# A change to a kernel

A Trainium2 kernel in Tile for eight cores. Each change is traced through the code before it is run; then its result is given, and at the end why.

## The inputs

From the reference program:

~~~python
kernel_name = 'mk_prb_d1_jaxref_r8_84eb24'
~~~

The reference program's inputs, by name, type and shape, before any split over the cores:

~~~text
L0_attn_hidden_states: bfloat16 [2, 1024, 256]
L0_attn_basis_q: bfloat16 [64, 256]
L0_attn_phase_q: bfloat16 [256, 64]
L0_attn_amp_q: bfloat16 [256, 64]
L0_attn_basis_k: bfloat16 [64, 256]
L0_attn_phase_k: bfloat16 [256, 64]
L0_attn_amp_k: bfloat16 [256, 64]
L0_attn_basis_v: bfloat16 [64, 256]
L0_attn_phase_v: bfloat16 [256, 64]
L0_attn_amp_v: bfloat16 [256, 64]
L0_attn_basis_o: bfloat16 [64, 256]
L0_attn_phase_o: bfloat16 [256, 64]
L0_attn_amp_o: bfloat16 [256, 64]
L0_ffn_w_norm: bfloat16 [256]
L0_ffn_w_router: bfloat16 [256, 32]
L0_ffn_w_gate: bfloat16 [32, 256, 176]
L0_ffn_w_up: bfloat16 [32, 256, 176]
L0_ffn_w_down: bfloat16 [32, 176, 256]
L0_ffn_sw_gate: bfloat16 [256, 704]
L0_ffn_sw_up: bfloat16 [256, 704]
L0_ffn_sw_down: bfloat16 [704, 256]
L0_ffn_w_shared_gate: bfloat16 [256, 1]
~~~

## The kernel

This version passes the check below.

~~~python
import numpy as np
import concourse.bass as bass
import concourse.tile as tile
from concourse import mybir
F32 = mybir.dt.float32
BF = mybir.dt.bfloat16
I32 = mybir.dt.int32
U32 = mybir.dt.uint32
ACT = mybir.ActivationFunctionType
ALU = mybir.AluOpType
AX = mybir.AxisListType
ET = mybir.EngineType
PSUM = bass.MemoryType.PSUM
DRAM = bass.MemoryType.DRAM
MAGIC = 12582912.0
H = 256
MAT = "qkvo"
def input_shard_spec():
    ep = ("core_a", "core_b", "hbm")
    return {
        "L0_ffn_w_gate": (ep, None, None),
        "L0_ffn_w_up": (ep, None, None),
        "L0_ffn_w_down": (ep, None, None),
    }
def _layout(parts):
    offs, n = {}, 0
    for name, w in parts:
        offs[name] = (n, w)
        n += w
    return offs, n
CB, NCB = _layout([("ident", 128), ("nident", 128), ("tris", 128), ("ones", 128), ("iota32", 32), ("iota16", 16), ("iota8", 8), ("tok", 32)])
CF, NCF = _layout([("mE", 64), ("mHi", 128), ("Esel", 4),
                   ("gE", 32), ("krow", 1), ("hm", 2)])
def _consts():
    p = np.arange(128)
    cb = np.zeros((128, NCB), np.float32)
    cf = np.zeros((128, NCF), np.float32)
    def put(a, lay, name, v):
        o, w = lay[name]
        a[:, o:o + w] = v
    put(cb, CB, "ident", np.eye(128))
    put(cb, CB, "nident", -np.eye(128))
    put(cb, CB, "tris", (p[:, None] < p[None, :]).astype(np.float32))
    put(cb, CB, "ones", 1.0)
    put(cb, CB, "iota32", np.arange(32)[None, :])
    put(cb, CB, "iota16", np.arange(16)[None, :])
    put(cb, CB, "iota8", np.arange(8)[None, :])
    cj = np.arange(16)
    put(cb, CB, "tok", np.concatenate([(cj % 2)[None, :] + 2 * p[:, None], (cj // 2 * 256)[None, :] + 0 * p[:, None]], 1))
    e_of, hi_of = p // 16, p % 16
    col = np.arange(64)
    put(cf, CF, "mE", (e_of[:, None] == col[None, :] % 32 // 8).astype(np.float32))
    col = np.arange(128)
    put(cf, CF, "mHi", (hi_of[:, None] == col[None, :] // 8).astype(np.float32))
    put(cf, CF, "Esel", (e_of[:, None] == np.arange(4)[None, :]).astype(np.float32))
    e = np.arange(32)
    put(cf, CF, "gE", (e // 4 * 512 + e % 4)[None, :])
    put(cf, CF, "krow", (p % 32 == 16).astype(np.float32)[:, None])
    put(cf, CF, "hm", 0.25 * (p[:, None] // 32 % 2 == np.arange(2)[None, :]))
    return cb, cf
def kernel(tc, ins, outs):
    nc = tc.nc
    I = {k.replace("L0_ffn_", "").replace("L0_attn_", ""): v for k, v in ins.items()}
    out = outs[0]
    pid = nc.partition_id()
    cb_np, cf_np = _consts()
    import ml_dtypes
    cb_d = nc.inline_tensor(cb_np.astype(ml_dtypes.bfloat16), name="own_cb")
    cf_d = nc.inline_tensor(cf_np, name="own_cf")
    groups = [list(range(8))]
    xflat = I["hidden_states"].rearrange("b s h -> (b s) h")
    with (
        tc.tile_pool(name="w", bufs=1) as wp,
        tc.tile_pool(name="d", bufs=1, space=DRAM) as dp,
        tc.tile_pool(name="psS", bufs=2, space=PSUM) as psS,
        tc.tile_pool(name="psT", bufs=2, space=PSUM) as psT,
        tc.tile_pool(name="psV", bufs=1, space=PSUM) as psV,
        tc.tile_pool(name="psM", bufs=1, space=PSUM) as psM,
        tc.tile_pool(name="work", bufs=2) as wk,
        tc.manual_schedule(engines={ET.PE, ET.DVE, ET.Activation, ET.Pool}),
    ):
        def T(shape, dt, name):
            return wp.tile(shape, dt, name=name)
        xb = T([128, 4, 2, H], BF, "xb")
        ph = T([128, 4, 2, 64], BF, "ph")
        am = T([128, 4, 2, 64], BF, "am")
        bas = T([64, 4, H], BF, "bas")
        cb = T([128, NCB], BF, "cb")
        cf = T([128, NCF], F32, "cf")
        wn = T([128, 2], BF, "wn")
        wr = T([128, 2, 33], BF, "wr")
        swg = T([128, 2, 704], BF, "swg")
        swu = T([128, 2, 704], BF, "swu")
        swd = T([128, 6, H], BF, "swd")
        wg = T([128, 4, 2, 176], BF, "wg")
        wu = T([128, 4, 2, 176], BF, "wu")
        wd = T([88, 4, 2, H], BF, "wd")
        def ld_ph(eng, i):
            eng.dma_start(out=ph[:, i], in_=I[f"phase_{MAT[i]}"].rearrange("(a p) h -> p a h", p=128))
        def ld_am(eng, i):
            eng.dma_start(out=am[:, i], in_=I[f"amp_{MAT[i]}"].rearrange("(a p) h -> p a h", p=128))
        def ld_bas(eng, i):
            eng.dma_start(out=bas[:, i], in_=I[f"basis_{MAT[i]}"][:, :])
        dmy = T([128, 1], F32, "dmy")
        wt = T([64, 2, 16, 32], BF, "wt")
        Va = T([128, 8, 16, 17], BF, "Va")
        Mz = T([128, 2, 4, 2, 128], BF, "Mz")
        mh = T([128, 10], F32, "mh")
        zz = T([128, 512], BF, "zz")
        nc.vector.memset(zz[:], 0.0)
        nc.vector.memset(dmy[:], 0.0)
        nc.vector.memset(mh[:], -0.5)
        nc.vector.memset(wt[:], 0.0)
        nc.vector.memset(Va[:, :, :, 16:17], 1.0)
        nc.vector.memset(Mz[:], 0.0)
        ld_ph(nc.scalar, 1)
        ld_ph(nc.scalar, 0)
        nc.scalar.dma_start(out=cb[:], in_=cb_d[:, :])
        ld_bas(nc.scalar, 1)
        ld_bas(nc.scalar, 0)
        nc.scalar.activation(out=dmy[:], in_=dmy[:], func=ACT.Sin)
        base = (pid // 4) * 1024
        for i in range(4):
            row = base + ((pid + i) % 4) * 256
            nc.sync.dma_start(
                out=xb[:, i], in_=xflat[bass.ds(row, 256), :].rearrange("(p j) h -> p j h", j=2))
        ld_am(nc.gpsimd, 1)
        ld_am(nc.gpsimd, 0)
        nc.gpsimd.dma_start(out=cf[:], in_=cf_d[:, :])
        nc.gpsimd.dma_start(out=wn[:], in_=I["w_norm"].rearrange("(a p) -> p a", p=128))
        nc.gpsimd.dma_start(out=wr[:, :, 0:32], in_=I["w_router"].rearrange("(a p) e -> p a e", p=128))
        nc.gpsimd.dma_start(out=wr[:, :, 32:33], in_=I["w_shared_gate"].rearrange("(a p) e -> p a e", p=128))
        ld_ph(nc.sync, 2)
        ld_ph(nc.sync, 3)
        ld_am(nc.sync, 2)
        ld_am(nc.sync, 3)
        ld_bas(nc.sync, 2)
        ld_bas(nc.sync, 3)
        for e in range(4):
            nc.sync.dma_start(out=wg[:, e], in_=I["w_gate"][e].rearrange("(a p) f -> p a f", p=128))
            nc.sync.dma_start(out=wu[:, e], in_=I["w_up"][e].rearrange("(a p) f -> p a f", p=128))
            nc.sync.dma_start(out=wd[:, e], in_=I["w_down"][e].rearrange("(f p) h -> p f h", p=88))
        nc.sync.dma_start(out=swg[:], in_=I["sw_gate"].rearrange("(a p) f -> p a f", p=128))
        nc.sync.dma_start(out=swu[:], in_=I["sw_up"].rearrange("(a p) f -> p a f", p=128))
        nc.sync.dma_start(out=swd[:, 0:5], in_=I["sw_down"][0:640].rearrange("(a p) h -> p a h", p=128))
        nc.sync.dma_start(out=swd[:64, 5], in_=I["sw_down"][640:704])
        def C(name, n=128):
            lay, t = (CB, cb) if name in CB else (CF, cf)
            o, w = lay[name]
            return t[:n, o:o + w]
        def pM(name):
            return psM.tile([128, 512], F32, tag="M", name=name)
        def pT(name):
            return psT.tile([128, 512], F32, tag="T", name=name)
        def pS(name):
            return psS.tile([128, 1024], F32, tag="S", name=name)
        y = T([128, 512], F32, "y")
        kk = T([128, 512], F32, "kk")
        sn = T([128, 512], F32, "sn")
        W = T([128, 4, 2, 64], BF, "W")
        def cos_a(i2, eng):
            c = slice(i2 * 256, i2 * 256 + 256)
            src = ph[:, 2 * i2:2 * i2 + 2].rearrange("p a b c -> p (a b c)")
            eng.tensor_scalar(out=y[:, c], in0=src, scalar1=float(1 / (2 * np.pi)), scalar2=0.25,
                              op0=ALU.mult, op1=ALU.add)
            eng.tensor_scalar(out=kk[:, c], in0=y[:, c], scalar1=MAGIC, scalar2=-MAGIC, op0=ALU.add, op1=ALU.add)
            eng.tensor_tensor(out=y[:, c], in0=y[:, c], in1=kk[:, c], op=ALU.subtract)
        def cos_s(i2):
            c = slice(i2 * 256, i2 * 256 + 256)
            nc.scalar.activation(out=sn[:, c], in_=y[:, c], func=ACT.Sin, scale=6.283185)
        def exp_table():
            nc.scalar.activation(out=dmy[:], in_=dmy[:], func=ACT.Exp)
        def cos_b(i2, eng):
            c = slice(i2 * 256, i2 * 256 + 256)
            eng.tensor_tensor(out=W[:, 2 * i2:2 * i2 + 2].rearrange("p a b c -> p (a b c)"), in0=sn[:, c],
                              in1=am[:, 2 * i2:2 * i2 + 2].rearrange("p a b c -> p (a b c)"), op=ALU.mult)
        st = T([128, 8, 6], F32, "st")
        mv = T([128, 8, 2], F32, "mv")
        nmr = T([128, 8], F32, "nmr")
        def xstats(i):
            for t in (2 * i, 2 * i + 1):
                nc.vector.bn_stats(out=st[:, t], in_=xb[:, t // 2, t % 2])
            for t in (2 * i, 2 * i + 1):
                nc.vector.bn_aggr(out=mv[:, t], in_=st[:, t])
        vv = T([128, 10], F32, "vv")
        rr_ = T([128, 10], F32, "rr_")
        rstd = rr_[:, 2:10]
        s_own = rr_[:, 0:2]
        def xrstd(i):
            c = slice(2 * i, 2 * i + 2)
            e = slice(2 + 2 * i, 4 + 2 * i)
            nc.vector.tensor_scalar(out=vv[:, e], in0=mv[:, c, 1], scalar1=1e-5, scalar2=None, op0=ALU.add)
            nc.gpsimd.tensor_tensor(out=rr_[:, e], in0=vv[:, e], in1=mh[:, e], op=ALU.pow)
        def x2scale():
            nc.vector.tensor_scalar(out=vv[:, 0:2], in0=mv[:, 0:2, 1], scalar1=1.0 + 1e-6, scalar2=1e-11,
                                    op0=ALU.mult, op1=ALU.add)
            nc.gpsimd.tensor_tensor(out=rr_[:, 0:2], in0=vv[:, 0:2], in1=mh[:, 0:2], op=ALU.pow)
        xn = T([128, 8, H], BF, "xn")
        xnT = T([128, 2, 1024], BF, "xnT")
        def xnorm(i, ts=(0, 1)):
            for t in ts:
                t += 2 * i
                nc.vector.tensor_scalar(out=xn[:, t], in0=xb[:, t // 2, t % 2], scalar1=mv[:, t, 0:1],
                                        scalar2=rstd[:, t:t + 1], op0=ALU.subtract, op1=ALU.mult)
        def xnorm_act(i):
            c = slice(2 * i, 2 * i + 2)
            nc.vector.scalar_tensor_tensor(out=nmr[:, c], in0=mv[:, c, 0], scalar=-1.0, in1=rstd[:, c],
                                           op0=ALU.mult, op1=ALU.mult)
            for t in (2 * i, 2 * i + 1):
                nc.scalar.activation(out=xn[:, t], in_=xb[:, t // 2, t % 2], func=ACT.Identity,
                                     scale=rstd[:, t:t + 1], bias=nmr[:, t:t + 1])
        def xtr(i, eng):
            ps = pT("psx")
            psb = ps[:, 0:256].bitcast(BF).rearrange("p (a t q) -> p a t q", a=2, t=2)
            for a in range(2):
                for t in range(2):
                    nc.tensor.transpose(psb[:, a, t], xn[:, 2 * i + t, a * 128:(a + 1) * 128], C("ident"))
            o = xnT[:, :, i * 256:(i + 1) * 256].rearrange("p a (t q) -> p a t q", t=2)
            if eng == "v":
                nc.vector.tensor_copy(out=o, in_=psb)
            else:
                nc.scalar.copy(o, psb)
        MTg = T([128, 4, 2, 2, 128], BF, "MTg")
        MTvo = T([128, 2, 2, H], BF, "MTvo")
        wt2 = T([64, 2, H], BF, "wt2")
        def w_tr(i2):
            ps = pM("psw")
            psb = ps[:64, 0:256].bitcast(BF)
            for m in range(2):
                for a in range(2):
                    nc.tensor.transpose(psb[:, m * 256 + a * 128:m * 256 + (a + 1) * 128], W[:, 2 * i2 + m, a], C("ident"))
            if i2 == 0:
                nc.scalar.copy(wt[:, :, :, 0:16], psb.rearrange("p (m h d) -> p m h d", m=2, d=16))
            else:
                nc.scalar.copy(wt2[:].rearrange("p m h -> p (m h)"), psb)
        def mt_g(g, ps):
            for m in range(2):
                for a in range(2):
                    c = (2 * m + a) * 128
                    nc.tensor.matmul(ps[:, c:c + 128], lhsT=bas[:, m, a * 128:(a + 1) * 128],
                                     rhs=wt[:, m, 4 * g:4 * g + 4].rearrange("p h d -> p (h d)"), start=True, stop=True)
            nc.scalar.copy(MTg[:, g].rearrange("p m a c -> p (m a c)"), ps[:, 0:512])
        def mt_vo(m, ps):
            for a in range(2):
                nc.tensor.matmul(ps[:, a * 256:(a + 1) * 256], lhsT=bas[:, 2 + m, a * 128:(a + 1) * 128],
                                 rhs=wt2[:, m], start=True, stop=True)
            nc.scalar.copy(MTvo[:, m].rearrange("p a c -> p (a c)"), ps[:, 0:512])
        KT = T([128, 4, 1024], BF, "KT")
        QTm = T([128, 4, 2, 256], BF, "QTm")
        QAm = T([128, 4, 2, 256], BF, "QAm")
        def kproj(g, hf, ps, eng):
            for a in range(2):
                nc.tensor.matmul(ps[:, 0:512], lhsT=MTg[:, g, 1, a], rhs=xnT[:, a, hf * 512:(hf + 1) * 512],
                                 start=(a == 0), stop=(a == 1))
            o = KT[:, g, hf * 512:(hf + 1) * 512]
            if eng == "vs":
                nc.vector.tensor_scalar(out=o[:, 0:256], in0=ps[:, 0:256], scalar1=C("krow"), scalar2=None, op0=ALU.add)
                nc.scalar.activation(out=o[:, 256:512], in_=ps[:, 256:512], func=ACT.Identity, bias=C("krow"))
            elif eng == "v":
                nc.vector.tensor_scalar(out=o, in0=ps[:, 0:512], scalar1=C("krow"), scalar2=None, op0=ALU.add)
            else:
                nc.scalar.activation(out=o, in_=ps[:, 0:512], func=ACT.Identity, bias=C("krow"))
        def qproj(g, ps):
            for a in range(2):
                nc.tensor.matmul(ps[:, 0:256], lhsT=MTg[:, g, 0, a], rhs=xnT[:, a, 0:256], start=(a == 0), stop=(a == 1))
            R["psq"] = ps
            q_ev(g, 0)
            if g > 0:
                q_ev(g, 1)
        def q_ev(g, sl):
            nc.scalar.activation(out=QTm[:, g, sl], in_=R["psq"][:, 0:256], func=ACT.Copy, scale=C("hm")[:, sl:sl + 1])
        def vproj(t2, ps):
            for t in range(2):
                kt = 2 * t2 + t
                for a in range(2):
                    nc.tensor.matmul(ps[:, t * 256:(t + 1) * 256], lhsT=xnT[:, a, kt * 128:(kt + 1) * 128],
                                     rhs=MTvo[:, 0, a], start=(a == 0), stop=(a == 1))
            nc.scalar.copy(Va[:, 2 * t2:2 * t2 + 2, :, 0:16], ps[:, 0:512].rearrange("p (t h d) -> p t h d", t=2, d=16))
        R = {}
        def warm(n):
            if "warm" not in R:
                R["warm"] = psV.tile([128, 512], F32, tag="V", name="warm")
            for _ in range(n):
                nc.tensor.matmul(R["warm"][:], lhsT=zz[:, 0:128], rhs=zz[:], start=True, stop=True)
        def prologue():
            warm(12)
            cos_a(0, nc.vector)
            cos_s(0)
            xstats(0)
            xrstd(0)
            cos_b(0, nc.vector)
            w_tr(0)
            warm(3)
            xstats(1)
            xrstd(1)
            mt_g(0, pM("psm0"))
            warm(1)
            xnorm(0)
            xtr(0, "s")
            warm(2)
            xstats(2)
            xrstd(2)
            xnorm_act(1)
            rt_xT()
            warm(3)
            xstats(3)
            xrstd(3)
            x2scale()
            rt_pool()
            xtr(1, "s")
            warm(2)
            xnorm(2)
            xnorm(3)
            xtr(2, "v")
            kproj(0, 0, pS("psk"), "s")
            xtr(3, "v")
            qproj(0, pM("psq"))
            cos_a(1, nc.vector)
            cos_s(1)
            cos_b(1, nc.gpsimd)
            warm(1)
            kproj(0, 1, pS("psk"), "vs")
            q_ev(0, 1)
            rt_mm()
        xs = T([128, 2, H], BF, "xs")
        xT = T([128, 2, 256], BF, "xT")
        x2T = T([128, 2, 256], BF, "x2T")
        wnf = T([128, 2], F32, "wnf")
        wrf = T([128, 2, 33], F32, "wrf")
        whl = T([128, 2, 2, 33], BF, "whl")
        csum = T([128, 33], F32, "csum")
        nmean = T([128, 2], F32, "nmean")
        lg = T([128, 2, 33], F32, "lg")
        m8 = T([128, 2, 8], F32, "m8")
        i8 = T([128, 2, 8], U32, "i8")
        idxf = T([128, 2, 4], BF, "idxf")
        eq = T([128, 2, 4, 32], BF, "eq")
        mk = T([128, 2, 32], BF, "mk")
        mk2 = T([128, 2, 2, 32], BF, "mk2")
        amask = T([128, 8, 2, 32], BF, "amask")
        def rt_pool():
            nc.gpsimd.tensor_scalar(out=nmean[:], in0=mv[:, 0:2, 0], scalar1=-1.0, scalar2=None, op0=ALU.mult)
            nc.gpsimd.tensor_copy(out=wnf[:], in_=wn[:])
            for a in range(2):
                nc.gpsimd.tensor_scalar(out=wrf[:, a], in0=wr[:, a], scalar1=wnf[:, a:a + 1], scalar2=None, op0=ALU.mult)
            nc.gpsimd.tensor_copy(out=whl[:, 0], in_=wrf[:])
            nc.gpsimd.tensor_tensor(out=whl[:, 1], in0=wrf[:], in1=whl[:, 0], op=ALU.subtract)
        def rt_xT():
            ps = pT("psxT")
            psb = ps[:, 0:256].bitcast(BF).rearrange("p (a t q) -> p a t q", a=2, t=2)
            for a in range(2):
                for t in range(2):
                    nc.tensor.transpose(psb[:, a, t], xb[:, 0, t, a * 128:(a + 1) * 128], C("ident"))
            nc.scalar.copy(xT[:].rearrange("p a (t q) -> p a t q", t=2), psb)
        def rt_mm():
            ps = pM("psr")
            R["ps"] = ps
            k = 0
            for a in range(2):
                for hl in range(2):
                    nc.tensor.matmul(ps[:, 0:33], lhsT=C("ones"), rhs=whl[:, hl, a], start=(k == 0), stop=(k == 3))
                    k += 1
            for j in range(2):
                k = 0
                for a in range(2):
                    for hl in range(2):
                        nc.tensor.matmul(ps[:, 64 + j * 33:97 + j * 33], lhsT=xT[:, a, j * 128:(j + 1) * 128],
                                         rhs=whl[:, hl, a], start=(k == 0), stop=(k == 3))
                        k += 1
            nc.scalar.copy(csum[:], ps[:, 0:33])
        def rt_top(k):
            ps = R["ps"]
            J = range(2)
            if k == 0:
                for j in J:
                    nc.vector.scalar_tensor_tensor(out=lg[:, j], in0=csum[:], scalar=nmean[:, j:j + 1],
                                                   in1=ps[:, 64 + j * 33:97 + j * 33], op0=ALU.mult, op1=ALU.add)
                for j in J:
                    nc.vector.max(out=m8[:, j], in_=lg[:, j, 0:32])
            if k == 1:
                for j in J:
                    nc.vector.max_index(out=i8[:, j], in_max=m8[:, j], in_values=lg[:, j, 0:32])
                nc.vector.tensor_copy(out=idxf[:], in_=i8[:, :, 0:4])
                iota32b = C("iota32").unsqueeze(1).unsqueeze(1).to_broadcast([128, 2, 4, 32])
                nc.vector.tensor_tensor(out=eq[:], in0=idxf[:].unsqueeze(3).to_broadcast([128, 2, 4, 32]), in1=iota32b,
                                        op=ALU.is_equal)
            if k == 2:
                nc.vector.tensor_tensor(out=mk2[:], in0=eq[:, :, 0:2], in1=eq[:, :, 2:4], op=ALU.add)
                nc.vector.tensor_tensor(out=mk[:], in0=mk2[:, :, 0], in1=mk2[:, :, 1], op=ALU.add)
        def rt_bcast():
            with tc.collective(replica_groups=groups, shared_outs=[amask[:]], sems=1) as cc:
                (recv,) = cc.sems
                inc = cc.remote_dma_broadcast_einops(amask[:], mk[:], remote_sem=recv, repeat="R p j e -> S p R j e")
                cc.wait_inc(recv, inc, acquire=[amask[:]])
        nm0 = T([128, 2], F32, "nm0")
        zs = T([128, 2], F32, "zs")
        ex = T([128, 2, 33], F32, "ex")
        w4 = T([128, 2, 4], F32, "w4")
        rz = T([128, 2], F32, "rz")
        sg = T([128, 2], F32, "sg")
        sgl = T([128, 2], F32, "sgl")
        def rt_nm():
            nc.gpsimd.tensor_tensor(out=nm0[:], in0=m8[:, :, 0], in1=s_own, op=ALU.mult)
            nc.gpsimd.tensor_scalar(out=nm0[:], in0=nm0[:], scalar1=-1.0, scalar2=None, op0=ALU.mult)
            nc.gpsimd.tensor_tensor(out=sgl[:], in0=lg[:, :, 32], in1=s_own, op=ALU.mult)
        def rt_w():
            for j in range(2):
                nc.scalar.activation(out=ex[:, j, 0:32], in_=lg[:, j, 0:32], func=ACT.Exp, bias=nm0[:, j:j + 1],
                                     scale=s_own[:, j:j + 1], accum_out=zs[:, j:j + 1])
                nc.scalar.activation(out=w4[:, j], in_=m8[:, j, 0:4], func=ACT.Exp, bias=nm0[:, j:j + 1],
                                     scale=s_own[:, j:j + 1])
            nc.scalar.activation(out=sg[:], in_=sgl[:], func=ACT.Tanh, scale=0.5)
            nc.gpsimd.tensor_scalar(out=sg[:], in0=sg[:], scalar1=0.25, scalar2=0.25, op0=ALU.mult, op1=ALU.add)
        def rt_w2():
            nc.vector.reciprocal(out=rz[:], in_=zs[:])
            for j in range(2):
                nc.gpsimd.tensor_scalar(out=w4[:, j], in0=w4[:, j], scalar1=rz[:, j:j + 1], scalar2=0.5,
                                        op0=ALU.mult, op1=ALU.mult)
        def x2_a():
            for j in range(2):
                nc.gpsimd.tensor_scalar(out=xs[:, j], in0=xb[:, 0, j], scalar1=mv[:, j, 0:1],
                                        scalar2=s_own[:, j:j + 1], op0=ALU.subtract, op1=ALU.mult)
        xtab = dp.tile([8, 128, 512], BF, name="xtab")
        def x2_bcast():
            with tc.collective(replica_groups=groups, shared_outs=[xtab[:]], sems=1) as cc:
                (recv,) = cc.sems
                inc = cc.remote_dma_broadcast_einops(xtab[:], xs[:].rearrange("p j h -> p (j h)"), remote_sem=recv,
                                                     repeat="R p f -> S R p f")
                cc.wait_inc(recv, inc, acquire=[xtab[:]])
        def x2_b():
            ps = pM("psx2")
            psb = ps[:, 0:256].bitcast(BF).rearrange("p (a t q) -> p a t q", a=2, t=2)
            for a in range(2):
                for t in range(2):
                    nc.tensor.transpose(psb[:, a, t], xs[:, t, a * 128:(a + 1) * 128], C("ident"))
            for a in range(2):
                nc.scalar.activation(out=x2T[:, a].rearrange("p (t q) -> p t q", t=2), in_=psb[:, a],
                                     func=ACT.Copy, scale=wnf[:, a:a + 1])
        pos = T([128, 8, 2, 32], F32, "pos")
        pm = T([128, 16, 4], F32, "pm")
        hi = T([128, 16, 4], F32, "hi")
        hib = T([128, 16, 4], BF, "hib")
        lo = T([128, 16, 4], F32, "lo")
        lob = T([128, 16, 4], BF, "lob")
        A = T([128, 16, 4, 16], BF, "A")
        Be = T([128, 16, 4, 8], BF, "Be")
        B = T([128, 16, 2, 4, 8], BF, "B")
        idx = T([128, 4], I32, "idx")
        xg = T([128, 4, H], BF, "xg")
        pid_p = nc.gpsimd.partition_id()
        am2 = T([128, 8, 32], BF, "am2")
        def po_am2():
            nc.gpsimd.tensor_tensor(out=am2[:], in0=amask[:, :, 0], in1=amask[:, :, 1], op=ALU.add)
        def po_mm():
            ps = pM("psp")
            R["psp"] = ps
            nc.tensor.matmul(ps[:, 0:256], lhsT=C("tris"), rhs=am2[:].rearrange("p c e -> p (c e)"), start=True, stop=False)
            for c in range(7):
                nc.tensor.matmul(ps[:, (c + 1) * 32:256], lhsT=C("ones"),
                                 rhs=am2[:, c].unsqueeze(1).to_broadcast([128, 7 - c, 32]), start=False, stop=(c == 6))
            psv = ps[:, 0:256].rearrange("p (c e) -> p c e", c=8)
            nc.scalar.copy(pos[:, :, 0], psv)
        def po_pool():
            nc.gpsimd.tensor_tensor(out=pos[:, :, 1], in0=pos[:, :, 0], in1=amask[:, :, 0], op=ALU.add)
            posl = pos[:].rearrange("p c j e -> p (c j) e")[:, :, bass.ds(pid_p * 4, 4)]
            mskl = amask[:].rearrange("p c j e -> p (c j) e")[:, :, bass.ds(pid_p * 4, 4)]
            nc.gpsimd.tensor_scalar(out=pm[:], in0=mskl, scalar1=-8192.0, scalar2=8192.0, op0=ALU.mult, op1=ALU.add)
            nc.gpsimd.tensor_tensor(out=pm[:], in0=pm[:], in1=posl, op=ALU.add)
            nc.gpsimd.tensor_scalar(out=hi[:], in0=pm[:], scalar1=0.125, scalar2=-0.4375, op0=ALU.mult, op1=ALU.add)
            nc.gpsimd.tensor_scalar(out=hib[:], in0=hi[:], scalar1=MAGIC, scalar2=-MAGIC, op0=ALU.add, op1=ALU.add)
            nc.gpsimd.tensor_scalar(out=lo[:], in0=hib[:], scalar1=-8.0, scalar2=None, op0=ALU.mult)
            nc.gpsimd.tensor_tensor(out=lob[:], in0=lo[:], in1=pm[:], op=ALU.add)
        def po_AB(k):
            if k == 0:
                nc.vector.tensor_tensor(
                    out=Be[:].rearrange("p c e h -> p (c e) h"),
                    in0=lob[:].rearrange("p c e -> p (c e)").unsqueeze(2).to_broadcast([128, 64, 8]),
                    in1=C("iota8").unsqueeze(1).to_broadcast([128, 64, 8]), op=ALU.is_equal)
            bev = Be[:].rearrange("p c e h -> p c (e h)")
            eng = nc.gpsimd if k == 0 else nc.vector
            eng.tensor_tensor(out=B[:, :, k].rearrange("p c e h -> p c (e h)"), in0=bev,
                              in1=C("tok")[:, 16 * k:16 * k + 16].unsqueeze(2).to_broadcast([128, 16, 32]), op=ALU.mult)
            if k == 1:
                nc.vector.tensor_tensor(
                    out=A[:].rearrange("p c e h -> p (c e) h"),
                    in0=hib[:].rearrange("p c e -> p (c e)").unsqueeze(2).to_broadcast([128, 64, 16]),
                    in1=C("iota16").unsqueeze(1).to_broadcast([128, 64, 16]), op=ALU.is_equal)
        o1 = T([64, 2, 4, 8], F32, "o1")
        o2 = T([64, 8], F32, "o2")
        o3 = T([64, 16, 8], F32, "o3")
        def po_list():
            ps = pM("psi")
            R["psi"] = ps
            for c in range(16):
                nc.tensor.matmul(ps[:64, 0:64], lhsT=A[:, c].rearrange("p e h -> p (e h)"),
                                 rhs=B[:, c].rearrange("p k e h -> p (k e h)"), start=(c == 0), stop=(c == 15))
        def po_list2():
            ps = R["psi"]
            nc.vector.tensor_tensor(out=o1[:].rearrange("p k e l -> p (k e l)"), in0=ps[:64, 0:64], in1=C("mE", 64), op=ALU.mult)
            nc.vector.tensor_reduce(out=o2[:], in_=o1[:].rearrange("p k e l -> p l (k e)"), axis=AX.X, op=ALU.add)
            nc.vector.tensor_tensor(out=o3[:], in0=o2[:].unsqueeze(1).to_broadcast([64, 16, 8]),
                                    in1=C("mHi", 64).rearrange("p (a b) -> p a b", b=8), op=ALU.mult)
        def po_list3():
            ps = R["psi"]
            nc.tensor.matmul(ps[:, 128:132], lhsT=o3[:].rearrange("p a b -> p (a b)"), rhs=C("Esel", 64), start=True, stop=True)
            nc.vector.tensor_copy(out=idx[:], in_=ps[:, 128:132])
            for e in range(4):
                nc.gpsimd.indirect_dma_start(
                    out=xg[:, e], out_offset=None, in_=xtab[:].rearrange("c p (j h) -> (c p j) h", j=2),
                    in_offset=bass.IndirectOffsetOnAxis(ap=idx[:, e:e + 1], axis=0))
        Rw = T([128, 2, 32], F32, "Rw")
        R2 = T([128, 2, 32], F32, "R2")
        eqR = T([128, 2, 4, 32], F32, "eqR")
        rows = T([128, 2, 4], F32, "rows")
        vld = T([128, 2, 4], F32, "vld")
        rowi = T([128, 2, 4], I32, "rowi")
        def own_a():
            pos_own = pos[:].rearrange("p c j e -> p c (j e)")[:, bass.ds(pid_p, 1)]
            nc.gpsimd.tensor_scalar(out=Rw[:].rearrange("p j e -> p (j e)").unsqueeze(1), in0=pos_own, scalar1=127.5,
                                    scalar2=8192.0, op0=ALU.is_gt, op1=ALU.mult)
            nc.gpsimd.tensor_scalar(out=R2[:].rearrange("p j e -> p (j e)").unsqueeze(1), in0=pos_own, scalar1=4.0,
                                    scalar2=None, op0=ALU.mult)
            nc.gpsimd.tensor_tensor(out=Rw[:], in0=Rw[:], in1=R2[:], op=ALU.add)
            nc.gpsimd.tensor_tensor(out=Rw[:], in0=Rw[:], in1=C("gE").unsqueeze(1).to_broadcast([128, 2, 32]), op=ALU.add)
            for j in range(2):
                nc.gpsimd.tensor_tensor(out=eqR[:, j], in0=eq[:, j], in1=Rw[:, j].unsqueeze(1).to_broadcast([128, 4, 32]),
                                        op=ALU.mult)
        def own_b():
            nc.vector.tensor_reduce(out=rows[:], in_=eqR[:], axis=AX.X, op=ALU.add)
            nc.gpsimd.tensor_scalar(out=vld[:], in0=rows[:], scalar1=4095.5, scalar2=None, op0=ALU.is_lt)
            nc.gpsimd.tensor_tensor(out=w4[:], in0=w4[:], in1=vld[:], op=ALU.mult)
            nc.gpsimd.tensor_scalar(out=rows[:], in0=rows[:], scalar1=4095.0, scalar2=None, op0=ALU.min)
            nc.gpsimd.tensor_copy(out=rowi[:], in_=rows[:])
        dg = T([128, 2, 4, 128], BF, "dg")
        def own_c():
            for j in range(2):
                for kq in range(4):
                    nc.gpsimd.tensor_scalar(out=dg[:, j, kq], in0=C("ident"), scalar1=w4[:, j, kq:kq + 1], scalar2=None,
                                            op0=ALU.mult)
        xgT = T([128, 2, 4, 128], BF, "xgT")
        hT = T([88, 4, 2, 128], BF, "hT")
        Y = T([128, 4, H], BF, "Y")
        th = T([88, 4, 256], F32, "th")
        def ff_tr(a):
            ps = pM("psg")
            psb = ps[:, 0:256].bitcast(BF).rearrange("p (e q) -> p e q", e=4)
            for e in range(4):
                nc.tensor.transpose(psb[:, e], xg[:, e, a * 128:(a + 1) * 128], C("ident"))
            nc.scalar.activation(out=xgT[:, a], in_=psb, func=ACT.Copy, scale=wnf[:, a:a + 1])
        def ff_up(e):
            ps = pM("pse")
            R["pse"] = ps
            psq = ps[:].rearrange("p (u f q) -> p u f q", u=2, f=2)
            for u, wt_ in enumerate((wg, wu)):
                for f in range(2):
                    for a in range(2):
                        nc.tensor.matmul(psq[:88, u, f], lhsT=wt_[:, e, a, f * 88:f * 88 + 88], rhs=xgT[:, a, e],
                                         start=(a == 0), stop=(a == 1))
            nc.scalar.activation(out=th[:, e], in_=ps[:88, 0:256], func=ACT.Tanh, scale=0.5)
        def ff_act(e):
            ps = R["pse"]
            nc.vector.scalar_tensor_tensor(out=th[:, e], in0=th[:, e], scalar=1.0, in1=ps[:88, 0:256],
                                           op0=ALU.add, op1=ALU.mult)
            nc.vector.tensor_tensor(out=hT[:, e].rearrange("p f q -> p (f q)"), in0=th[:, e], in1=ps[:88, 256:512],
                                    op=ALU.mult)
        def ff_dn(e2):
            ps = pM("psy")
            for ee in range(2):
                e = e2 * 2 + ee
                for f in range(2):
                    nc.tensor.matmul(ps[:, ee * 256:(ee + 1) * 256], lhsT=hT[:, e, f], rhs=wd[:, e, f],
                                     start=(f == 0), stop=(f == 1))
            nc.scalar.copy(Y[:, 2 * e2:2 * e2 + 2].rearrange("p e h -> p (e h)"), ps[:])
        ytab = dp.tile([8, 128, 1024], BF, name="ytab")
        yk = T([128, 2, 4, H], BF, "yk")
        def ff_bcast():
            with tc.collective(replica_groups=groups, shared_outs=[ytab[:]], sems=1) as cc:
                (recv,) = cc.sems
                inc = cc.remote_dma_broadcast_einops(ytab[:], Y[:].rearrange("p e h -> p (e h)"), remote_sem=recv,
                                                     repeat="R p f -> S R p f")
                cc.wait_inc(recv, inc, acquire=[ytab[:]])
            ytf = ytab[:].rearrange("c p (e h) -> (c p e) h", e=4)
            for j in range(2):
                for kq in range(4):
                    nc.gpsimd.indirect_dma_start(
                        out=yk[:, j, kq], out_offset=None, in_=ytf,
                        in_offset=bass.IndirectOffsetOnAxis(ap=rowi[:, j, kq:kq + 1], axis=0))
        hs_ = T([128, 6, 256], BF, "hs")
        acc = T([128, 2, H], F32, "acc")
        xx = T([128, 2, H], F32, "xx")
        def sh_up(f):
            fn = 128 if f < 5 else 64
            ps = pS("pssh")
            R["pssh"] = ps
            for u, wt_ in enumerate((swg, swu)):
                for a in range(2):
                    nc.tensor.matmul(ps[:fn, u * 256:(u + 1) * 256], lhsT=wt_[:, a, f * 128:f * 128 + fn], rhs=x2T[:, a],
                                     start=(a == 0), stop=(a == 1))
            tt = wk.tile([128, 256], F32, tag="tt", name="tt")
            R["tt"] = tt
            nc.scalar.activation(out=tt[:fn], in_=ps[:fn, 0:256], func=ACT.Tanh, scale=0.5)
        def sh_act(f):
            fn = 128 if f < 5 else 64
            ps, tt = R["pssh"], R["tt"]
            nc.vector.scalar_tensor_tensor(out=tt[:fn], in0=tt[:fn], scalar=1.0, in1=ps[:fn, 0:256],
                                           op0=ALU.add, op1=ALU.mult)
            nc.vector.tensor_tensor(out=hs_[:fn, f], in0=tt[:fn], in1=ps[:fn, 256:512], op=ALU.mult)
        def sh_xx():
            nc.gpsimd.tensor_tensor(out=xx[:], in0=xb[:, 0], in1=xn[:, 0:2], op=ALU.add)
        def sh_dn():
            ps = pM("psd")
            R["psd"] = ps
            for j in range(2):
                for f in range(6):
                    fn = 128 if f < 5 else 64
                    nc.tensor.matmul(ps[:, j * 256:(j + 1) * 256], lhsT=hs_[:fn, f, j * 128:(j + 1) * 128],
                                     rhs=swd[:fn, f], start=(f == 0), stop=(f == 5))
        def sh_acc():
            ps = R["psd"]
            for j in range(2):
                nc.vector.scalar_tensor_tensor(out=acc[:, j], in0=ps[:, j * 256:(j + 1) * 256], scalar=sg[:, j:j + 1],
                                               in1=xx[:, j], op0=ALU.mult, op1=ALU.add)
        attn = T([128, 2, H], BF, "attn")
        rd = T([128, 2, 16], F32, "rd")
        aT = T([128, 2, 256], BF, "aT")
        PTs, PVs = {}, {}
        def head(i):
            g, r = divmod(i, 4)
            sl, up = divmod(r, 2)
            return g, sl, up, 4 * g + 2 * up + sl
        def a_S(i, qt):
            g, sl, up, h = head(i)
            r = slice(64 * up, 64 * up + 64)
            ps = pS("pss")
            for hf in range(2):
                nc.tensor.matmul(ps[:, hf * 512:(hf + 1) * 512], lhsT=QTm[r, g, sl, qt * 128:(qt + 1) * 128],
                                 rhs=KT[r, g, hf * 512:(hf + 1) * 512], start=True, stop=True)
                yield
            c = 64 * up + 32 * sl + 16
            nc.vector.tensor_reduce(out=Mz[:, qt, g, sl, c:c + 1], in_=ps[:], axis=AX.X, op=ALU.max)
        def a_QA(m):
            g, sl = divmod(m, 2)
            ps = pM("psqa")
            nc.tensor.matmul(ps[:, 0:256], lhsT=C("ident"), rhs=QTm[:, g, sl], start=True, stop=False)
            for qt in range(2):
                nc.tensor.matmul(ps[:, qt * 128:(qt + 1) * 128], lhsT=Mz[:, qt, g, sl], rhs=C("nident"), start=False,
                                 stop=(qt == 1))
            nc.scalar.copy(QAm[:, g, sl], ps[:, 0:256])
        def a_T(i, half):
            g, sl, up, h = head(i)
            r = slice(64 * up, 64 * up + 64)
            if half == 0:
                PTs[i] = wk.tile([128, 8, 256], BF, tag="PT", name="PT", bufs=3)
            PT = PTs[i]
            for t2 in (2 * half, 2 * half + 1):
                ps = pT("pst")
                for t in range(2):
                    kt = 2 * t2 + t
                    nc.tensor.matmul(ps[:, t * 256:(t + 1) * 256], lhsT=KT[r, g, kt * 128:(kt + 1) * 128],
                                     rhs=QAm[r, g, sl], start=True, stop=True)
                nc.scalar.activation(out=PT[:, 2 * t2:2 * t2 + 2].rearrange("p t q -> p (t q)"), in_=ps[:], func=ACT.Exp)
                yield
        def a_PV(i, qt):
            g, sl, up, h = head(i)
            if i % 8 == 0 and qt == 0:
                PVs[0] = psV.tile([128, 8, 2, 17], F32, tag="V", name="pv")
            pv, PT = PVs[0], PTs[i]
            for kt in range(8):
                nc.tensor.matmul(pv[:, h % 8, qt], lhsT=PT[:, kt, qt * 128:(qt + 1) * 128], rhs=Va[:, kt, h],
                                 start=(kt == 0), stop=(kt == 7))
            if i % 8 == 7 and qt == 1:
                b = h // 8
                nc.vector.reciprocal(out=rd[:, :, b * 8:(b + 1) * 8], in_=pv[:, :, :, 16].rearrange("p h q -> p q h"))
                for q in range(2):
                    nc.vector.tensor_tensor(
                        out=attn[:, q, b * 128:(b + 1) * 128].rearrange("p (h d) -> p h d", d=16),
                        in0=pv[:, :, q, 0:16],
                        in1=rd[:, q, b * 8:(b + 1) * 8].unsqueeze(2).to_broadcast([128, 8, 16]), op=ALU.mult)
        def a_tr(b):
            ps = pM("psat")
            psb = ps[:, 0:128].bitcast(BF)
            for t in range(2):
                nc.tensor.transpose(psb[:, t * 128:(t + 1) * 128], attn[:, t, b * 128:(b + 1) * 128], C("ident"))
            nc.scalar.copy(aT[:, b], psb)
        fin = T([128, 2, H], BF, "fin")
        every = T([128, 2, 8, H], BF, "every")
        def f_mm0():
            ps = pS("psf")
            R["psf"] = ps
            for j in range(2):
                nc.tensor.matmul(ps[:, j * 512:j * 512 + 256], lhsT=aT[:, 0, j * 128:(j + 1) * 128], rhs=MTvo[:, 1, 0],
                                 start=True, stop=False)
        def f_mm1():
            ps = R["psf"]
            for j in range(2):
                for kq in range(4):
                    nc.tensor.matmul(ps[:, j * 512:j * 512 + 256], lhsT=dg[:, j, kq], rhs=yk[:, j, kq], start=False, stop=False)
        pre_, post_ = {}, {}
        def pre(hs, *fns):
            pre_.setdefault(hs, []).extend(fns)
        def post(hs, *fns):
            post_.setdefault(hs, []).extend(fns)
        NH = 16
        LT = 10
        LV = 13
        prologue()
        for m in range(8):
            post(4 * m + 6, lambda m=m: a_QA(m))
        pre(0, lambda: rt_top(0))
        post(0, lambda: rt_top(1), lambda: rt_top(2), rt_bcast, rt_nm, x2_a, x2_bcast, lambda: w_tr(1))
        post(1, lambda: mt_g(1, pT("psm")), lambda: mt_vo(0, pT("psm")))
        post(2, lambda: kproj(1, 0, pT("psk"), "s"))
        post(3, lambda: kproj(1, 1, pT("psk"), "s"), exp_table)
        post(4, lambda: qproj(1, pT("psq")), po_am2)
        post(5, po_mm, po_pool, lambda: vproj(0, pT("psv")))
        post(6, lambda: vproj(1, pT("psv")))
        post(7, lambda: vproj(2, pT("psv")), lambda: mt_g(2, pT("psm")))
        pre(8, lambda: po_AB(0))
        post(8, lambda: vproj(3, pT("psv")), lambda: mt_g(3, pT("psm")))
        pre(9, lambda: po_AB(1))
        post(9, rt_w, lambda: kproj(2, 0, pT("psk"), "s"))
        post(10, po_list)
        pre(11, po_list2)
        post(11, po_list3, rt_w2, own_a)
        post(12, lambda: kproj(2, 1, pM("psk"), "s"))
        post(13, lambda: qproj(2, pM("psq")), sh_xx)
        post(15, lambda: kproj(3, 0, pM("psk"), "s"))
        post(16, lambda: kproj(3, 1, pM("psk"), "s"))
        post(17, lambda: qproj(3, pM("psq")))
        pre(16, own_b)
        post(16, lambda: ff_tr(0), own_c)
        post(17, lambda: ff_tr(1))
        post(19, lambda: ff_up(0))
        pre(20, lambda: ff_act(0))
        post(20, lambda: ff_up(1))
        pre(21, lambda: ff_act(1))
        post(21, lambda: ff_up(2))
        pre(22, lambda: ff_act(2))
        post(23, lambda: ff_up(3))
        pre(24, lambda: ff_act(3))
        post(24, lambda: ff_dn(0))
        post(25, lambda: ff_dn(1), ff_bcast)
        post(27, x2_b)
        post(28, lambda: mt_vo(1, pM("psm")))
        for f in range(6):
            post(32 + f, lambda f=f: sh_up(f))
            pre(33 + f, lambda f=f: sh_act(f))
        post(38, sh_dn)
        pre(39, sh_acc)
        post(39, lambda: a_tr(0))
        post(40, f_mm0)
        post(42, f_mm1)
        for hs in range(2 * NH + LV):
            s, half = divmod(hs, 2)
            for fn in pre_.get(hs, []):
                fn()
            gs = []
            if s < NH:
                gs.append(a_S(s, half))
            if 0 <= hs - LT < 2 * NH:
                gs.append(a_T(*divmod(hs - LT, 2)))
            for _ in range(3):
                for x in gs:
                    next(x, None)
            if 0 <= hs - LV < 2 * NH:
                a_PV(*divmod(hs - LV, 2))
            for fn in post_.get(hs, []):
                fn()
        ps = R["psf"]
        po_ = pM("psat")
        for j in range(2):
            psb = po_[:, j * 64:j * 64 + 64].bitcast(BF)
            nc.tensor.transpose(psb, attn[:, j, 128:256], C("ident"))
            nc.scalar.copy(aT[:, 1, j * 128:(j + 1) * 128], psb)
            nc.tensor.matmul(ps[:, j * 512:j * 512 + 256], lhsT=aT[:, 1, j * 128:(j + 1) * 128], rhs=MTvo[:, 1, 1],
                             start=False, stop=True)
            nc.vector.tensor_tensor(out=fin[:, j], in0=ps[:, j * 512:j * 512 + 256], in1=acc[:, j], op=ALU.add)
        of = out[:, :, :].rearrange("b (c p j) h -> p (b c) j h", p=128, j=2)
        with tc.collective(replica_groups=groups, shared_outs=[every[:]], sems=2) as cc:
            for j in range(2):
                inc = cc.remote_dma_broadcast_einops(every[:, j], fin[:, j], remote_sem=cc.sems[j], repeat="R p h -> S p R h")
            for j in range(2):
                cc.wait_inc(cc.sems[j], inc, acquire=[every[:, j]])
                nc.sync.dma_start(out=of[:, 0:4, j], in_=every[:, j, 0:4])
                nc.scalar.dma_start(out=of[:, 4:8, j], in_=every[:, j, 4:8])
~~~

## The check

Each version is built for the chip and then run in the instruction-level simulator with its race detector on. The run must end, and the outputs must be finite and agree with the reference within bounds. A version can fail by a data race, a semaphore race, a deadlock, NaN or inf, wrong values, a read of memory that it has not written, or a refusal by the build. The simulator fills memory that was never written with NaN and refuses most reads of bytes that still belong to an earlier tile. Tile gives a tile its slot at its first write; tiles of one tag take their slots in the order in which the code first writes them, while other ready work may be reordered; a deadlock over slots is found when the kernel is built.

## Change 1, to the kernel above

~~~diff
--- before.py
+++ after.py
@@ -282,6 +282,12 @@
                 R["warm"] = psV.tile([128, 512], F32, tag="V", name="warm")
             for _ in range(n):
                 nc.tensor.matmul(R["warm"][:], lhsT=zz[:, 0:128], rhs=zz[:], start=True, stop=True)
+        def warm_half(i):
+            up = head(i)[2]
+            r = slice(64 * (1 - up), 64 * (1 - up) + 64)
+            for _ in range(2):
+                nc.tensor.matmul(R["warm"][:], lhsT=zz[r, 0:128], rhs=zz[r], start=True, stop=True)
+                yield
         def prologue():
             warm(12)
             cos_a(0, nc.vector)
@@ -315,13 +321,13 @@
             kproj(0, 0, pS("psk"), "s")
             xtr(3, "v")
             qproj(0, pM("psq"))
-            cos_a(1, nc.vector)
-            cos_s(1)
-            cos_b(1, nc.gpsimd)
+            cos_a(1, nc.gpsimd)
             warm(1)
             kproj(0, 1, pS("psk"), "vs")
             q_ev(0, 1)
+            warm(1)
             rt_mm()
+            warm(1)
         xs = T([128, 2, H], BF, "xs")
         xT = T([128, 2, 256], BF, "xT")
         x2T = T([128, 2, 256], BF, "x2T")
@@ -353,7 +359,7 @@
                     nc.tensor.transpose(psb[:, a, t], xb[:, 0, t, a * 128:(a + 1) * 128], C("ident"))
             nc.scalar.copy(xT[:].rearrange("p a (t q) -> p a t q", t=2), psb)
         def rt_mm():
-            ps = pM("psr")
+            ps = pT("psr")
             R["ps"] = ps
             k = 0
             for a in range(2):
@@ -477,8 +483,7 @@
                     in0=lob[:].rearrange("p c e -> p (c e)").unsqueeze(2).to_broadcast([128, 64, 8]),
                     in1=C("iota8").unsqueeze(1).to_broadcast([128, 64, 8]), op=ALU.is_equal)
             bev = Be[:].rearrange("p c e h -> p c (e h)")
-            eng = nc.gpsimd if k == 0 else nc.vector
-            eng.tensor_tensor(out=B[:, :, k].rearrange("p c e h -> p c (e h)"), in0=bev,
+            nc.gpsimd.tensor_tensor(out=B[:, :, k].rearrange("p c e h -> p c (e h)"), in0=bev,
                               in1=C("tok")[:, 16 * k:16 * k + 16].unsqueeze(2).to_broadcast([128, 16, 32]), op=ALU.mult)
             if k == 1:
                 nc.vector.tensor_tensor(
@@ -707,12 +712,12 @@
         for m in range(8):
             post(4 * m + 6, lambda m=m: a_QA(m))
         pre(0, lambda: rt_top(0))
-        post(0, lambda: rt_top(1), lambda: rt_top(2), rt_bcast, rt_nm, x2_a, x2_bcast, lambda: w_tr(1))
-        post(1, lambda: mt_g(1, pT("psm")), lambda: mt_vo(0, pT("psm")))
-        post(2, lambda: kproj(1, 0, pT("psk"), "s"))
-        post(3, lambda: kproj(1, 1, pT("psk"), "s"), exp_table)
-        post(4, lambda: qproj(1, pT("psq")), po_am2)
-        post(5, po_mm, po_pool, lambda: vproj(0, pT("psv")))
+        post(0, lambda: rt_top(1), lambda: rt_top(2), rt_bcast, rt_nm, x2_a, x2_bcast, lambda: mt_g(1, pT("psm")))
+        post(1, lambda: cos_s(1), lambda: cos_b(1, nc.gpsimd), lambda: kproj(1, 0, pT("psk"), "s"))
+        post(2, lambda: kproj(1, 1, pT("psk"), "s"), exp_table)
+        post(3, lambda: w_tr(1), lambda: qproj(1, pT("psq")), po_am2)
+        post(4, lambda: mt_vo(0, pT("psm")), po_mm, po_pool)
+        post(5, lambda: vproj(0, pT("psv")))
         post(6, lambda: vproj(1, pT("psv")))
         post(7, lambda: vproj(2, pT("psv")), lambda: mt_g(2, pT("psm")))
         pre(8, lambda: po_AB(0))
@@ -757,6 +762,8 @@
             gs = []
             if s < NH:
                 gs.append(a_S(s, half))
+            if hs < LT:
+                gs.append(warm_half(s))
             if 0 <= hs - LT < 2 * NH:
                 gs.append(a_T(*divmod(hs - LT, 2)))
             for _ in range(3):
~~~

### Trace

1. The hunks, in order.
   - A new generator `warm_half(i)` does two zero matmuls on one 64-row half of `zz` into `R["warm"]` (pool psV, tag V, one bank).
   - In the prologue, `cos_a(1)` moves from the vector engine to gpsimd, `cos_s(1)` and `cos_b(1)` leave, and two `warm(1)` calls are added around `rt_mm`.
   - `rt_mm` takes its PSUM from tag T (2 slots) instead of tag M (1 slot).
   - `po_AB(1)` does its multiply into `B[:, :, 1]` on gpsimd.
   - Posts 0 to 5 are reordered: `mt_g(1)`, `cos_s(1)`, `cos_b(1)`, `kproj(1,*)`, `exp_table`, `w_tr(1)`, `qproj(1)`, `po_am2`, `mt_vo(0)`, `po_mm`, `po_pool`, `vproj(0)`.
   - The main loop appends `warm_half(s)` while `hs < 10`.

2. `warm_half`: names and operands. `head` is defined in `kernel` before the main loop calls the generator, and `R["warm"]` is set by the prologue's `warm(12)`. For s=0, `divmod(0,4)` gives r=0, so up=0 and the slice is 64:128. For s=1, r=1 and up=1, so the slice is 0:64. For s=4, up=0 again. `zz[r, 0:128]` is [64,128] and `zz[r]` is [64,512]; both start at partition 64 or 0 and the output is 512 fp32, one bank. `nc.vector.memset(zz[:], 0.0)` wrote all rows. The operands are legal and written.

3. Do two row tiles write the warm bank at once? The Trainium skill's PSUM page says TensorE writes from different row tiles into one bank × quadrant collide and that software must keep them apart. The rows used are: hs 0,1 rows 64-127; hs 2,3 rows 0-63; hs 4,5 rows 64-127; hs 6,7 rows 0-63; hs 8,9 rows 64-127. The half switches after hs 1, 3, 5 and 7.
   - After hs 1, post(1) issues `kproj(1, 0)`, with K=128.
   - After hs 3, post(3) issues `w_tr(1)` and `qproj(1)`, whose operands span 128 partitions.
   - After hs 5, post(5) issues `vproj(0)`, K=128.
   - After hs 7, post(7) issues `vproj(2)`, K=128, then the 64-row `mt_g(2)`.

   Every switch has a matmul over all row groups in between, and the TensorE page gives matmuls program order in start and end. A full-array matmul occupies both halves, so the old half must stream out before the new one begins. The prologue's last warm is full-height, and hs 0 to hs 1 keeps the same half, so post(0)'s 64-row `mt_g(1)` separates nothing that needs it.

4. Does `warm_half` share a bank with the `a_S` it interleaves with? `a_S` writes `pS("pss")`, two slots of two banks; the warm tile is the psV bank. Trip hs=0 issues `a_S` hf0 on rows 0-63, warm on rows 64-127, `a_S` hf1, warm, then the `reduce_max`-style `tensor_reduce` from S. The banks differ. The third `next` only runs the tail of each generator.

5. Slot V. `pv` is allocated at hs=13 (`hs - LV` = 0), with its first write there. The last warm write is at hs=9, so the single V slot can be released before `pv` is written. No later code touches `R["warm"]`. Closed by `if hs < LT` with LT=10.

6. Tag T with `psr`. First writes run xtr(2), xtr(3), `psr`, then `mt_g(1)`, `kproj(1,0)`. `psr` reuses the slot xtr(2) evacuated with `nc.vector.tensor_copy`. It is read by `nc.scalar.copy(csum[:], ps[:, 0:33])` and by `rt_top(0)` at pre(0). `rt_top(1)` and `rt_top(2)` bind `ps` but never read it. `mt_g(1)` takes xtr(3)'s slot and `kproj(1,0)` at post(1) takes `psr`'s after pre(0), so no cycle forms. The three groups in `psr` are each completed before the next `start=True`, so clearing bits harms nothing.

7. Tag M. `psq` of `qproj(0)` is last read by `q_ev(0, 1)` in the prologue. Next come `psw` of `w_tr(1)` at post(3), `psp` at post(4), and `psqa` at post(6). Each is copied out by ScalarE right after its matmuls. `R["psq"]` is overwritten by `qproj(1)` at post(3), after `q_ev(0, 1)`.

8. `cos_a(1, nc.gpsimd)`. Its operands `ph`, `y` and `kk` are in SBUF, which gpsimd can reach. `tensor_scalar` with the MAGIC pair appears on gpsimd in `po_pool`, and a gpsimd subtract in `rt_pool`. Columns 256:512 of `y` and `kk` are disjoint from the first half's. Reads and writes stay on the same partitions, so the cross-core warning of the GPSIMD page does not bite.

9. Do any readers now precede their writers?
   - `cos_s(1)` at post(1) reads `y` from the prologue and writes `sn`.
   - `cos_b(1)` follows and writes `W[:, 2:4]`; `w_tr(1)` at post(3) reads it and writes `wt2`.
   - `mt_vo(0)` at post(4) reads `wt2` and writes `MTvo[:, 0]`; `vproj(0)` at post(5) reads that.
   - `mt_g(1)` at post(0) needs `wt`, written by `w_tr(0)`, and feeds `kproj(1,*)` at posts 1 and 2 and `qproj(1)` at post 3.
   - Group 1's first `a_S` is s=4 at hs=8, after all of these.
   - `po_am2` at post(3) precedes `po_mm` at post(4).

   The chain holds.

10. Is there a cross-core cycle through Pool? `cos_b(1)` now follows both broadcasts in Pool's order, and PE waits for it at `w_tr(1)`. The broadcasts need `mk` (from `rt_top(2)`, fed by the prologue's `rt_mm`) and `xs` (from `x2_a`). Neither needs `W` or any PE work after post(0). Every core can send its `mk` before it needs another's data, and neither broadcast needs `cos_b(1)`, so there is no cycle.

11. Sin and Exp. `cos_s(1)` precedes `exp_table` at post(2). The ScalarE page says a table load is placed before every activation that needs one, so the results are unaffected either way.

12. `po_AB(1)`. `bev` and `tok` are SBUF bf16, and the products are at most 255 and 1792 = 7·256, exact in bf16. `po_list` at post(10) reads `B` after pre(9). No PSUM operand reaches gpsimd.

13. Weighing. Nothing found leads to a fault. The riskiest new access is the alternating row tiles in the warm bank; it closes on the full-height matmuls at posts 1, 3, 5 and 7, such as `kproj(1, 0, pT("psk"), "s")`. What remains is a detector stricter than that argument. The forecast is a pass.

Verdict before the run: it passes the check (chance of passing: 87 in 100).

### Result

The version failed with a data race.

~~~text
concourse.bass_interp.WorkerRaceCondition: Worker process crashed during simulation: 1 (exit code 1), 2 (exit code 1), 3 (exit code 1), 4 (exit code 1), 5 (exit code 1), 6 (exit code 1), 7 (exit code 1), 8 (exit code 1)
Worker 1 raised bass_rust.PsumBankConflict: PSUM bank conflict (core 0): PE WRITE(warm_266) and the earlier PE WRITE(warm_266) both use PSUM bank 6, partitions 0-31, and nothing orders them: the earlier instruction is PE instruction #168 and engine PE is only synchronized with PE instructions through #160. PSUM collision: two Tensor Engine matmuls from different row tiles (stationary operands at SBUF partitions 64 and 0, tiling mode 64x128) write the same PSUM bank quadrant (partitions 0-127 and 0-127) without ordering. The PE array runs different row tiles of one tiling mode concurrently; on  [cut]
Prior Instruction I-452 :  PE Matmult out=[dt.float32@warm_266_set:[[512, 128], [1, 512]]] in=[dt.bfloat16@zz_142_set+32768:[[512, 64], [1, 512]], dt.bfloat16@zz_142_set+32768:[[512, 64], [1, 128]]] start_tensor_calc=True stop_tensor_calc=True tile_size=(64, 128) tile_position=(64, 0) ldweights=False  layer=timed_kernel
Current Instruction I-462 :  PE Matmult out=[dt.float32@warm_266_set:[[512, 128], [1, 512]]] in=[dt.bfloat16@zz_142_set:[[512, 64], [1, 512]], dt.bfloat16@zz_142_set:[[512, 64], [1, 128]]] start_tensor_calc=True stop_tensor_calc=True tile_size=(64, 128) tile_position=(0, 0) ldweights=False  layer=timed_kernel
Prior Instruction Traceback:
File "kernel.py", line 771, in kernel
next(x, None)
File "kernel.py", line 289, in warm_half
nc.tensor.matmul(R["warm"][:], lhsT=zz[r, 0:128], rhs=zz[r], start=True, stop=True)
~~~

## Trying a fix

The message names two TensorE writes of `warm_266` in bank 6: I-452 has its stationary operand at SBUF partition 64, I-462 at partition 0, both in mode 64x128 over partitions 0-127. In `warm_half`, s=0 uses rows 64-127 and s=1 uses rows 0-63, so the pair is the switch from hs 1 to hs 2. The earlier one is PE #168, while PE is synchronized only through #160. Step 3 saw this switch but closed it with the full-height matmuls of `kproj(1, 0)`; queue order past them is no completion wait. The text after "concurrently; on" is cut. A repair can supply a wait at each of the four switches. All eight banks are taken, so a second bank is not free. A VectorE read of `R["warm"]` ending each head makes the next half wait.

~~~diff
--- before.py
+++ after.py
@@ -283,9 +283,12 @@
             for _ in range(n):
                 nc.tensor.matmul(R["warm"][:], lhsT=zz[:, 0:128], rhs=zz[:], start=True, stop=True)
-        def warm_half(i):
+        wsc = T([128, 1], F32, "wsc")
+        def warm_half(i, half):
             up = head(i)[2]
             r = slice(64 * (1 - up), 64 * (1 - up) + 64)
-            for _ in range(2):
+            for k in range(2):
                 nc.tensor.matmul(R["warm"][:], lhsT=zz[r, 0:128], rhs=zz[r], start=True, stop=True)
+                if half == 1 and k == 1:
+                    nc.vector.tensor_copy(out=wsc[:], in_=R["warm"][:, 0:1])
                 yield
         def prologue():
@@ -764,5 +767,5 @@
                 gs.append(a_S(s, half))
             if hs < LT:
-                gs.append(warm_half(s))
+                gs.append(warm_half(s, half))
             if 0 <= hs - LT < 2 * NH:
                 gs.append(a_T(*divmod(hs - LT, 2)))
~~~

The read waits for the old half's last matmul, and the new half's first write waits for the read, so all four switches gain a completion order. The fifth read, at hs 9, precedes `pv` at hs 13. The waits follow program order, and every broadcast is sent without needing them, so no cycle appears. `wsc` adds four bytes per partition. The remaining risk is a second fault among the reordered posts that this early stop hid. Chance of passing: 82 in 100.

The patched version passed the check.

The pass confirms that a VectorE read at each switch orders the two halves; the patched version was not run on a chip. It cures the fault; the hs 9 read is spare. At each switch PE now also waits for VectorE's read. `wsc` holds four bytes per partition, but its slot is padded to 32. "A second bank is not free" is too strong: tag M is free at hs 2, after `q_ev(0, 1)`. "Every broadcast is sent without needing them" fails for `ff_bcast` and the last one, whose PE work follows the waits.

## Why change 1 failed

The Trainium skill's PSUM page decides it: different row tiles of one tiling mode may not write one bank quadrant at the same time, and software must order them. In the kernel before the change, tag V held only full-height warm and PV matmuls. A real overlap on a chip raises error 1004, per that page; whether a full-height matmul in between prevents it was not run, so harm is unclear.

The trace in hindsight. Step 3 went wrong. It raised the exact question, cited the rule, listed the switches, and closed with "A full-array matmul occupies both halves, so the old half must stream out before the new one begins." That was an inference: the TensorE page gives matmul start and end in program order but also shows row tiles starting about 4 ns apart, and the PSUM page leaves synchronization between row tiles to software.

The sign in the printed code was that `R["warm"][:]` had no reader in the main loop that could make PE wait on another engine. `kproj(1, 0)` does wait for the ScalarE copy of `MTg`, but that copy waits only for the matmuls of `mt_g(1)`, which were issued before those of hs 1. Step 13 repeated the closure and reduced the remaining risk to a stricter detector. The switches after hs 3, 5 and 7 have the same shape and were not run apart. Steps 4 to 12 named no second fault, and the patched version, which keeps those changes, passed.

To carry over. When matmuls from different row tiles of one tiling mode write one PSUM bank quadrant, look for a completion wait that orders them, or a separate bank for each row tile; queue order and a full-height matmul in between did not satisfy this check.
